# A change to a kernel

A Trainium2 kernel in raw Bass. Each change is traced through the code before it is run; then its result is given, and at the end why.

## The inputs

From the reference program:

~~~python
kernel_name = 'mk_gnn_ffn_d2_gnn_r8_8fb75c'
~~~

The reference program's inputs, by name, type and shape:

~~~text
x: float32 [1250, 512]
src: int32 [20000]
dst: int32 [20000]
edge_weight: float32 [20000]
L0_gnn_eps: float32 []
L0_gnn_W1: float32 [512, 1024]
L0_gnn_b1: float32 [1024]
L0_gnn_g1: float32 [1024]
L0_gnn_be1: float32 [1024]
L0_gnn_W2: float32 [1024, 512]
L0_gnn_b2: float32 [512]
L0_gnn_g2: float32 [512]
L0_gnn_be2: float32 [512]
L0_ffn_gate_w: float32 [1, 512, 8]
L0_ffn_experts: float32 [8, 512, 512]
L1_gnn_weight: float32 [512, 512]
L1_ffn_rw: float32 [7, 512]
L1_ffn_rb: float32 [7]
L1_ffn_w1: float32 [8, 512, 2048]
L1_ffn_b1: float32 [8, 2048]
L1_ffn_w2: float32 [8, 2048, 512]
L1_ffn_b2: float32 [8, 512]
~~~

## The kernel

This version passes the check below. Parts that the changes do not touch are left out, as marked.

~~~python
from contextlib import ExitStack
import numpy as np
import concourse.bass as bass
from concourse import mybir
F32 = mybir.dt.float32
F32R = mybir.dt.float32r
F16 = mybir.dt.float16
BF16 = mybir.dt.bfloat16
I32 = mybir.dt.int32
ACT = mybir.ActivationFunctionType
ALU = mybir.AluOpType
X = mybir.AxisListType.X
N = 1250
D = 512
TR = 125
NT = N // TR
# ... lines 17 to 27 left out
SLOTS = 2
# ... lines 29 to 37 left out
NE = 8
TOP = N // NE
PLACES = 160
NP = NE * PLACES
CH = PLACES // 2
NG = NP // 128
# ... lines 44 to 55 left out
DG_TOP, DG_STEP, DG_FIRST, DG_END = 0, 8, 16, 18
# ... lines 57 to 62 left out
C_SEL = C_W2K + NW
C_Q = C_SEL + 2 * SLOTS
C_G = C_Q + 128
C_TOKEN = C_G + NG
C_END = C_TOKEN + 2 * NT
def shape_constants():
# ... lines 69 to 83 left out
    c[:, C_SEL:C_Q] = (2 * p[:, None, None] + np.arange(2)[:, None] - np.arange(SLOTS)).reshape(128, 2 * SLOTS)
# ... lines 85 to 89 left out
    c[:, C_Q:C_G] = np.arange(128)
    c[:, C_G:C_TOKEN] = np.arange(NG)
    token = TR * np.arange(NT)[None] + p[:, None]
    c[:, C_TOKEN:] = np.stack([token // 128 * 128, token % 128], 2).reshape(128, 2 * NT)
    digits = np.zeros((128, DG_END), np.float32)
    tried = np.zeros((128, len(SHIFTS) + 1), np.float32)
    for r, s in enumerate(SHIFTS):
# ... lines 97 to 99 left out
        digits[:, DG_TOP + r] = np.where(used, TOP, 2 * N)
    for r in range(len(SHIFTS)):
        digits[:, DG_STEP + r] = (0 if r == HIGH - 1 else tried[:, r + 1]) - tried[:, r]
    digits[:, DG_FIRST] = tried[:, 0]
    digits[:, DG_FIRST + 1] = tried[:, HIGH]
    return c, digits
# ... lines 106 to 124 left out
class Steps:
    def __init__(self, semaphore):
        self.engine, self.semaphore, self.n = None, semaphore, 0
    def on(self, engine):
        self.engine = engine
        return self
    def mark(self, ins):
        ins.then_inc(self.semaphore, 1)
        self.n += 1
        return self.n
    def wait(self, n=None):
        self.engine.wait_ge(self.semaphore, self.n if n is None else n)
    def then(self, ins):
        n = self.mark(ins)
        self.wait()
        return n
# ... lines 141 to 145 left out
def phase_adjacency(nc, sem, g):
    RING = 3
    LOAD = 5
    room = Room(nc, g.scratch_at)
# ... lines 150 to 169 left out
    room = Room(nc, CUT_END)
# ... lines 171 to 177 left out
    at = Record()
# ... lines 179 to 208 left out
    later_loads = [
        (g.digits[:, :], g.bits_d), (g.eps0[:, :], g.gnn0_eps.partition_broadcast(128)),
# ... lines 211 to 247 left out
    with nc.Block() as block:
        @block.sync
        def _(sp):
# ... lines 251 to 253 left out
            sp.dma_start(g.edge_consts[:, :], g.consts_d[:, C_COL:C_Q]).then_inc(tables_loaded, 16)
# ... lines 255 to 262 left out
        def _(v):
            s = g.steps.on(v)
# ... lines 265 to 268 left out
            s.then(v.tensor_scalar(win_i[:, :], raw_i[:, 1, :], float(WIN_MUL), 0.0, ALU.mult, ALU.add))
# ... lines 270 to 278 left out
            s.then(v.tensor_scalar(scaled_i[:, :], raw_i[:, 0, :], float(SRC_MUL), float(16 << SRC_SHIFT),
                                   ALU.mult, ALU.add))
            s.then(v.tensor_single_scalar(high_i[:, :], scaled_i[:, :], SRC_SHIFT, ALU.logical_shift_right))
            s.mark(v.scalar_tensor_tensor(out=keylow[:, 1, :], in0=high_i[:, :], scalar=-float(TR),
                                          in1=raw_i[:, 0, :], op0=ALU.mult, op1=ALU.add))
            s.then(v.scalar_tensor_tensor(out=part_key[:, :], in0=win_i[:, :], scalar=float(KEY - WIN),
                                          in1=raw_i[:, 1, :], op0=ALU.mult, op1=ALU.add))
            at.keyed = s.mark(v.scalar_tensor_tensor(out=keylow[:, 0, :], in0=high_i[:, :], scalar=float(WIN),
# ... lines 287 to 290 left out
            s.then(v.tensor_scalar(meets1[:, :], ext[:, 0], g.rowno[0:NW, :], None, ALU.is_le))
# ... lines 292 to 299 left out
            s.then(v.tensor_scalar(lohi[:, 0:1], ends[:, 0:1], 256.0, float(NB - 1), ALU.add, ALU.min))
            at.diag = s.mark(v.tensor_scalar(diag[:, :], g.ident[0:NW, 0:NW], lohi[:, 0:1], None, ALU.mult))
            at.span = s.mark(v.scalar_tensor_tensor(out=span[:, :], in0=lohi[:, 1:2], scalar=-float(SLOTS),
# ... lines 303 to 305 left out
            at.chosen = s.mark(v.tensor_tensor(
                chosen[:, :, :, :].rearrange("q h u w -> q (h u) w"),
                g.psum[0:EQ, 2, 0:NW].unsqueeze(1).to_broadcast(shape),
                g.slot_at[0:EQ, :].unsqueeze(2).to_broadcast(shape), ALU.is_equal))
# ... lines 310 to 316 left out
            m, need = v.alloc_register("more_made_blocks"), v.alloc_register("more_used_needed")
# ... lines 318 to 323 left out
            for n in range(NSETS):
# ... lines 325 to 331 left out
                v.tensor_tensor(L[:, n % RING, 0:pairs], g.lows[0:EB, :].unsqueeze(1).to_broadcast(shape),
                                g.pair_low[:, windows, :].rearrange("p w u -> p (w u)").unsqueeze(2).to_broadcast(shape),
                                ALU.is_equal).then_inc(low_made, 1)
                if n == 0:
                    v.wait_ge(turned, KEY_PICKED)
                    s.then(v.tensor_tensor(g.pair_key[:, :, :].rearrange("p w u -> p u w"),
                                           picked(PICK_KEY).rearrange("p (u w) -> p u w", u=SLOTS),
                                           g.w2k[0:EB, :].unsqueeze(1).to_broadcast([EB, SLOTS, NW]), ALU.subtract))
# ... lines 340 to 342 left out
                v.tensor_tensor(E[:, n % RING, 0:pairs], g.columns[0:EB, :].unsqueeze(1).to_broadcast(shape),
                                g.pair_key[:, windows, :].rearrange("p w u -> p (w u)").unsqueeze(2).to_broadcast(shape),
                                ALU.is_equal).then_inc(column_made, 1)
                v.reg_mov(need, m)
                with v.Fori(0, extra[n % LOAD]) as k:
                    lo = load_first(v, first, n)
                    v.wait_ge(more_used, v.snap(need))
                    for j in range(pairs // SLOTS):
                        b = lo[j] + k
                        v.tensor_scalar(L_more[:, n % 2, j, :], g.lows[0:EB, :],
                                        g.by_block[:, 1, bass.ds(b + SLOTS, 1)], None, ALU.is_equal)
                        ins = v.tensor_scalar(E_more[:, n % 2, j, :], g.columns[0:EB, :],
                                              float(KEY * (n * SET + j + 1)),
                                              g.by_block[:, 0, bass.ds(b + SLOTS, 1)], ALU.add, ALU.is_equal)
                    ins.then_inc(more_made, 1)
                    v.reg_add(m, m, 1)
                    v.reg_add(need, m, 1)
# ... lines 360 to 388 left out
        def _(t):
            t.sem_inc(more_used, 2)
            t.sem_inc(drained, 2 * RING)
            t.wait_ge(g.steps.semaphore, at.spread)
# ... lines 393 to 397 left out
            t.wait_ge(g.steps.semaphore, at.keyed)
# ... lines 399 to 405 left out
            t.wait_ge(g.steps.semaphore, at.diag)
            t.matmul(g.psum[0:EQ, 2, 0:NW], g.ones[0:NW, 0:EQ], diag[:, :],
                     start=True, stop=True).then_inc(turned, 1)
            t.wait_ge(g.steps.semaphore, at.span)
            t.transpose(g.psum[0:1, ROWS, 0:NW], lohi[:, 0:1], g.ident[0:NW, 0:NW])
            t.transpose(g.psum[0:1, ROWS, NW:2 * NW], span[:, :], g.ident[0:NW, 0:NW]).then_inc(turned, 1)
            t.wait_ge(g.steps.semaphore, at.chosen)
# ... lines 413 to 417 left out
            t.wait_ge(g.steps.semaphore, at.blocks)
# ... lines 419 to 421 left out
            for n in range(NSETS):
# ... lines 423 to 429 left out
                if n in TILE_SET:
                    i = TILE_SET[n]
                    if i == 0:
                        t.wait_ge(g.steps.semaphore, at.vecs)
# ... lines 434 to 492 left out
        def _(a):
# ... lines 494 to 501 left out
            a.wait_ge(g.steps.semaphore, at.blocks)
# ... lines 503 to 597 left out
def phase_gnn0(nc, sem, g):
# ... lines 599 to 601 left out
    at = A1_END + A0_BYTES
# ... lines 603 to 608 left out
    room = Room(nc, A1_END + 2 * COLS)
# ... lines 610 to 654 left out
    with nc.Block() as block:
# ... lines 656 to 669 left out
        def _(q):
# ... lines 671 to 674 left out
            q.tensor_tensor(g.gate_part[:, :, :], by_tile, g.rstd[:, :].unsqueeze(2).to_broadcast(shape),
                            ALU.mult).then_inc(gate_step, 1)
            q.tensor_tensor(g.gate_base[:, :, :], g.shift[:, :].unsqueeze(2).to_broadcast(shape),
                            gate_sum.unsqueeze(1).to_broadcast(shape), ALU.mult).then_inc(gate_step, 1)
# ... lines 679 to 810 left out
        def _(v):
            s = g.steps.on(v)
# ... lines 813 to 877 left out
            for i in range(2):
                cut2(i)
            norm1(KH0 - 1)
            for i in range(2, len(order2)):
                cut2(i)
            for b, (lo, hi) in enumerate(BLOCKS):
                for d in range(KD):
                    v.wait_ge(m2_drained, KD * b + d + 1)
                    made = s.mark(v.bn_stats(bn.stats[:, d * 3 + b, :], g.yT[:, d, lo:hi]))
                    if b == 2 and d:
                        s.wait(made - 1 if d == 1 else made - 2)
                        s.mark(v.bn_aggr(bn.mv4[:, d - 1, :], bn.stats[:, 3 * d - 3:3 * d, :]))
            s.wait(made)
            s.then(v.bn_aggr(bn.mv4[:, KD - 1, :], bn.stats[:, 3 * KD - 3:3 * KD, :]))
            bn_scale_shift(v, s, g, m2_var, m2_dev, 1, bn.mv4[:, :, 0], bn.mv4[:, :, 1], g.b2v[:, :], g.g2v[:, :],
                           g.be2v[:, :], bn.scale[:, 0:KD], None,
                           [bn.a[:, 0:KD], bn.b[:, 0:KD], bn.c[:, 0:KD], bn.d[:, 0:KD]])
            v.tensor_tensor(bn.shift[:, 0:KD], bn.b[:, 0:KD], g.be2v[:, :], ALU.add).then_inc(m2_scaled, 1)
def turn_y(g):
    def produce(t, i, out):
        for d in range(KD):
            ins = t.transpose(out[:, d * 128:(d + 1) * 128], g.yT[:, d, i * TR:(i + 1) * TR], g.ident[:, :])
        return ins
    return produce
def project(g):
    def produce(t, i, out):
        c = slice(i * TR, (i + 1) * TR)
        for k in range(KD):
            ins = cut_products(t, out, (g.gthi[:, k, c], g.gtlo[:, k, c]),
                               (g.WThi[:, k, :], g.WTlo[:, k, :]), k == 0, k == KD - 1)
        return ins
    return produce
def turn_groups():
    return [(t, c, min(4, NT - c)) for t in range(NT) for c in range(t, NT, 4)]
TURNS = len(turn_groups())
TURNS_IN_SINKHORN = SINKHORN + 2
assert TURNS == TURNS_IN_SINKHORN + len(SHIFTS)
def turn_bank(i):
    return 2 * (i % 3) if i < TURNS_IN_SINKHORN else 5
def turn_tensor(t, g, turned, moved, i):
    r, c0, n = turn_groups()[i]
    if i >= TURNS_IN_SINKHORN:
        t.wait_ge(moved, 2 * i)
    elif i >= 3:
        t.wait_ge(moved, 2 * (i - 2))
    for j in range(n):
        t.transpose(g.psum[0:TR, turn_bank(i), j * TR:(j + 1) * TR],
                    g.A1T[0:TR, c0 + j, r * TR:(r + 1) * TR], g.ident[0:TR, 0:TR])
        ins = t.transpose(g.psum[0:TR, turn_bank(i) + 1, j * TR:(j + 1) * TR],
                          g.A1T[0:TR, r, (c0 + j) * TR:(c0 + j + 1) * TR], g.ident[0:TR, 0:TR])
    ins.then_inc(turned, 1)
def turn_scalar(a, g, turned, moved, i):
    r, c0, n = turn_groups()[i]
    a.wait_ge(turned, i + 1)
    a.activation(g.A1T[0:TR, r, c0 * TR:(c0 + n) * TR], g.psum[0:TR, turn_bank(i), 0:n * TR],
                 ACT.Copy).then_inc(moved, 1)
    a.wait_ge(moved, 2 * i + 1)
    a.activation(g.A1T[0:TR, c0:c0 + n, r * TR:(r + 1) * TR],
                 g.psum[0:TR, turn_bank(i) + 1, 0:n * TR].rearrange("p (c w) -> p c w", c=n),
                 ACT.Copy).then_inc(moved, 1)
def phase_route(nc, sem, g, produce, rows):
    room = Room(nc, g.route_at)
    gT = g.gT
    P16 = room("plan_sixteen_times", [TR, NT, NE, 16], F32)
    above_c = room("above_candidate", [128, N], F32)
    assert room.next <= g.route_end
    room = Room(nc, g.route_at2)
    gates = room("gates", [TR, NT, NE], F32)
    gate_shift = room("gate_shift", [TR, NT, NE], F32)
    tables = room("place_tables", [128, C_END - C_Q], F32)
    tables16 = room("place_tables_bf16", [128, C_TOKEN - C_Q], BF16)
    hot_place = room("place_onehot", [TR, NT, 128], BF16)
    hot_group = room("group_onehot", [TR, NT, NG], BF16)
    token_part = room("token_by_group", [TR, NT, NG, 2], BF16)
    token = room("token_of_place_f32", [128, NG], F32)
    place_i = room("place_i", [TR, NT], I32)
    digits_i = room("place_digits_i", [TR, 2, NT], I32)
    digits = room("place_digits", [TR, 2, NT], BF16)
    plan = room("plan", [TR, NT, NE], F32)
    rank, chosen = (room(name, [TR, NE, NT], F32) for name in ("rank", "chosen"))
# ... lines 958 to 963 stand in the diff
    rcol = small("rcol", [TR, NE], F32)
    rowsum = small("rowsum", [TR, NT], F32)
    rrow = small("rrow", [TR, NT], F32)
    bits = small("threshold_bits", [128, 1], I32)
    low_bits = small("threshold_low_bits", [128, 1], I32)
    cand = small("candidate_bits", [128, 1], I32)
    count = small("count", [128, 1], F32)
    enough = small("enough", [128, 1], BF16)
    diag = small("threshold_diag", [128, NE], F32)
    need = small("need", [TR, NE], F32)
    place = small("place", [TR, NT], F32)
    is_out = small("is_out", [TR, NT], F32)
    at = Record()
    at.tried = [None] * len(SHIFTS)
    produced = sem("c_produced")
    added = sem("c_added")
    stats = g.norm.next_rows()
    normed = sem("c_normed")
    gated = sem("r_gated")
    copied = sem("r_copied")
    to_sum = sem("r_to_sum")
    moved = sem("r_moved")
    to_count = sem("r_to_count")
    counted = sem("r_counted")
    back = sem("r_back")
    applied = sem("r_applied")
    turned_a = sem("r_turned_a")
# ... lines 991 to 996 stand in the diff
    by_expert = plan[:, :, :].rearrange("p t e -> p e t")
    def flat(ap):
        return ap.rearrange("p e t -> p (e t)")
    def make_bf16(v, s):
        for to, of in ((ident16, g.ident), (ones16, g.ones), (blk16, g.blk16)):
            s.mark(v.tensor_copy(to[:, :], of))
        s.mark(v.tensor_tensor(upto16[:, :], g.upto, g.ones, ALU.subtract))
        at.steps_made = s.mark(v.tensor_copy(step16[:, :], g.digits[:, DG_STEP:DG_END]))
    with nc.Block() as block:
        @block.vector
        def _(v):
            s = g.steps.on(v)
            lo, hi = BLOCKS[0]
            for d in range(KD // 2, KD):
                at.scaled = s.mark(v.tensor_scalar(g.yT[:, d, lo:hi], g.yT[:, d, lo:hi], g.bn.scale[:, d:d + 1],
                                                   g.bn.shift[:, d:d + 1], ALU.mult, ALU.add))
            for d in range(KD // 2, KD):
                s.wait(at.scaled - (KD - 1 - d))
                at.applied = s.mark(v.tensor_scalar(g.yT[:, d, lo:hi], g.yT[:, d, lo:hi], 0.0, None, ALU.max))
            make_bf16(v, s)
            norm = NormSteps(v, s, g, stats)
            for i in range(NT + NormSteps.LAG):
                if i < NT:
                    v.wait_ge(produced, i + 1)
                    v.tensor_tensor(g.x_rows[:, i, :], g.x_rows[:, i, :], g.psum[0:TR, i % 4, :],
                                    ALU.add).then_inc(added, 1)
                    v.wait_ge(added, i + 1)
                else:
                    if i == NT + 1:
                        v.wait_ge(moved, 1)
                        s.mark(v.tensor_tensor(gates[:, :, :], g.gate_base[:, :, :],
                                               g.psum[0:TR, 7, 0:NT * NE].rearrange("p (t e) -> p t e", t=NT), ALU.add))
                norm.step(i)
            def cut_rest(e, i):
                half = slice(i % 2 * 256, (i % 2 + 1) * 256)
                v.wait_ge(w_hi, KD * e + i // 2 + 1)
                v.tensor_tensor((g.ewlo0, g.ewlo1)[e][:, i // 2, half], g.eraw[:, e, i // 2, half],
                                (g.ewhi0, g.ewhi1)[e][:, i // 2, half].bitcast(F32), ALU.subtract).then_inc(w_lo, 1)
            shape = [TR, NT, NE]
            v.wait_ge(stats.ready, stats.after(NT - 1))
            s.wait()
            s.mark(v.tensor_tensor(gates[:, :, :], gates[:, :, :], g.rstd[:, :].unsqueeze(2).to_broadcast(shape),
                                   ALU.mult))
            s.then(v.tensor_tensor(gate_shift[:, :, :], g.shift[:, :].unsqueeze(2).to_broadcast(shape),
                                   g.x_gates[:, NT * NE:(NT + 1) * NE].unsqueeze(1).to_broadcast(shape), ALU.mult))
            s.then(v.tensor_tensor(gates[:, :, :], gates[:, :, :], gate_shift[:, :, :], ALU.add))
            s.then(v.tensor_scalar(plan[:, :, :], gates[:, :, :], FLOOR, None, ALU.max))
            for i in range(SINKHORN):
                v.tensor_reduce(colsum[:, :], by_expert, X, ALU.add).then_inc(to_sum, 1)
                cut_rest(0, i)
                v.wait_ge(moved, i + 2)
                s.then(v.reciprocal(rcol[:, :], g.psum[0:TR, 6, 0:NE]))
                s.then(v.tensor_tensor(plan[:, :, :], plan[:, :, :], rcol[:, :].unsqueeze(1).to_broadcast([TR, NT, NE]),
                                       ALU.mult))
                s.then(v.tensor_reduce(rowsum[:, :], plan[:, :, :], X, ALU.add))
                s.then(v.reciprocal(rrow[:, :], rowsum[:, :]))
                s.then(v.tensor_tensor(plan[:, :, :], plan[:, :, :], rrow[:, :].unsqueeze(2).to_broadcast([TR, NT, NE]),
                                       ALU.mult))
            at.planned = s.mark(v.tensor_copy(P16[:, :, :, :], plan[:, :, :].unsqueeze(3).to_broadcast(
                [TR, NT, NE, 16])))
            v.wait_ge(moved, SINKHORN + 2)
            for r, shift in enumerate(SHIFTS):
                if r:
                    v.wait_ge(counted, r)
                if r < HIGH:
                    at.tried[r] = s.then(v.tensor_copy(cand[:, :], g.psum[:, 7, 16:17]))
                else:
                    if r == HIGH:
                        s.mark(v.tensor_copy(bits[:, :], g.psum[:, 7, 16:17]))
                    at.tried[r] = s.then(v.tensor_copy(low_bits[:, :], g.psum[:, 7, 17:18]))
                    s.then(v.tensor_tensor(cand[:, :], bits[:, :], low_bits[:, :], ALU.bitwise_or))
                s.then(v.tensor_scalar(above_c[:, :].rearrange("p (b c) -> p b c", b=5), V, cand[:, :].bitcast(F32),
                                       0.0, ALU.is_ge, ALU.add, accum_out=count[:, :]))
                v.tensor_scalar(enough[:, :], count[:, :], g.digits[:, DG_TOP + r:DG_TOP + r + 1], float(2**shift),
                                ALU.is_ge, ALU.mult).then_inc(to_count, 1)
                cut_rest(1, r)
            v.wait_ge(counted, len(SHIFTS))
            s.then(v.tensor_copy(low_bits[:, :], g.psum[:, 7, 17:18]))
            s.then(v.tensor_tensor(bits[:, :], bits[:, :], low_bits[:, :], ALU.bitwise_or))
# ... lines 1076 to 1082 stand in the diff
                                   X, ALU.add))
# ... lines 1084 to 1126 stand in the diff
        @block.tensor
        def _(t):
            def gate_part(j):
                b, d = divmod(j, KD)
                lo, hi = BLOCKS[b]
                ins = t.matmul(g.psum[0:NE, 4 + b, 0:hi - lo], g.gate[:, d, :], g.yT[:, d, lo:hi],
                               start=d == 0, stop=d == KD - 1)
                if d == KD - 1:
                    ins.then_inc(gated, 1)
            def gate_turn(b):
                t.wait_ge(copied, b + 1)
                for i in ((0, 1, 2), (3, 4, 5), (6, 7, 8, 9))[b]:
                    ins = t.transpose(g.psum[0:TR, 7, i * NE:(i + 1) * NE], gT[:, i * TR:(i + 1) * TR],
                                      g.ident[0:NE, 0:NE])
                return ins
            for i in range(NT):
                if i == 0:
                    t.wait_ge(g.steps.semaphore, at.applied)
                    t.wait_ge(applied, 2)
                elif i in (3, 6):
                    t.wait_ge(applied, 2 + KD * (i // 3))
                if i >= 4:
                    t.wait_ge(added, i - 3)
                produce(t, i, g.psum[0:TR, i % 4, :]).then_inc(produced, 1)
                if 3 <= i < 9:
                    gate_part(2 * i - 6)
                    gate_part(2 * i - 5)
            gate_turn(0)
            gate_turn(1)
            gate_turn(2).then_inc(moved, 1)
            t.wait_ge(added, NT)
            turn_tensor(t, g, turned_a, moved_a, 0)
            for i in range(SINKHORN):
                t.wait_ge(to_sum, i + 1)
                t.matmul(g.psum[0:TR, 6, 0:NE], g.ones[0:TR, 0:TR], colsum[:, :], start=True,
                         stop=True).then_inc(moved, 1)
                turn_tensor(t, g, turned_a, moved_a, 1 + i)
            turn_tensor(t, g, turned_a, moved_a, 1 + SINKHORN)
            t.wait_ge(g.steps.semaphore, at.steps_made)
            for c in range(2):
                t.matmul(g.psum[:, 7, 16 + c:17 + c], ident16[:, :],
                         step16[:, DG_FIRST - DG_STEP + c:DG_FIRST - DG_STEP + c + 1], start=c == 0, stop=False,
                         skip_group_check=True)
            t.wait_ge(g.steps.semaphore, at.planned)
            t.wait_ge(moved_a, 2 * TURNS_IN_SINKHORN)
            for i in range(NT):
                ins = t.transpose(g.psum[:, i // 2, i % 2 * TR:(i % 2 + 1) * TR],
                                  P16[:, i, :, :].rearrange("p e c -> p (e c)"), g.ident[0:TR, 0:TR])
            ins.then_inc(moved, 1)
            for r in range(len(SHIFTS)):
                column = g.psum[:, 7, 16:17] if r < HIGH else g.psum[:, 7, 17:18]
                t.wait_ge(g.steps.semaphore, at.tried[r])
                t.matmul(column, ident16[:, :], step16[:, r:r + 1], start=False, stop=False, skip_group_check=True)
                turn_tensor(t, g, turned_a, moved_a, TURNS_IN_SINKHORN + r)
                t.wait_ge(to_count, r + 1)
                t.matmul(column, blk16[:, :], enough[:, :], start=False, stop=True,
                         skip_group_check=True).then_inc(counted, 1)
            def over_tokens(bank, weights, of):
                return t.matmul(g.psum[0:TR, bank, 0:NE * NT], weights[0:TR, 0:TR], flat(of[:, :, :]), start=True,
# ... lines 1186 to 1201 stand in the diff
        @block.scalar
        def _(a):
            def apply(b, d):
                lo, hi = BLOCKS[b]
                a.activation(g.yT[:, d, lo:hi], g.yT[:, d, lo:hi], ACT.Relu, bias=g.bn.shift[:, d:d + 1],
                             scale=g.bn.scale[:, d:d + 1]).then_inc(applied, 1)
            def cut_w(e, k):
                a.wait_ge(g.w_loaded[e], 16)
                a.activation((g.ewhi0, g.ewhi1)[e][:, k, :], g.eraw[:, e, k, :], ACT.Copy).then_inc(w_hi, 1)
            for d in range(KD // 2):
                apply(0, d)
            for d in range(KD):
                apply(1, d)
            for i in range(NT + 2):
                j = i - 2
                if i < NT:
                    deviation(a, g, stats, i)
                if i in (1, 2):
                    apply(2, 2 * i - 2)
                    apply(2, 2 * i - 1)
                if 0 <= j < NT:
                    a.wait_ge(stats.ready, stats.after(j))
                    norm_rows(a, g, rows, j).then_inc(normed, 1)
                if i in (3, 5, 7):
                    b = (i - 3) // 2
                    lo, hi = BLOCKS[b]
                    a.wait_ge(gated, b + 1)
                    a.activation(gT[:, lo:hi], g.psum[0:NE, 4 + b, 0:hi - lo], ACT.Copy).then_inc(copied, 1)
            for i in range(TURNS):
                turn_scalar(a, g, turned_a, moved_a, i)
                if i < 2 * KD:
                    cut_w(i // KD, i % KD)
        @block.gpsimd
# ... lines 1235 to 1240 stand in the diff
                sp.dma_start(g.eraw[:, e], g.experts[e].rearrange("(k p) d -> p k d", p=128)).then_inc(
                    g.w_loaded[e], 16)
            sp.dma_start(tables[:, :], g.consts_d[:, C_Q:C_END]).then_inc(tables_in, 16)
            for t in range(NT):
                sp.wait_ge(normed, t + 1)
                sp.dma_start(g.c_d[t * TR:(t + 1) * TR, :], g.c_rows[:, t, :]).then_inc(g.c_stored, 16)
            for e in range(2):
                sp.wait_ge(w_lo, len(SHIFTS) * (e + 1))
                sp.dma_start(g.eraw[:, e], g.experts[e + 2].rearrange("(k p) d -> p k d", p=128)).then_inc(
                    g.w_loaded[e], 16)
class Gather1:
    RING = 3
    EARLY = 3
    def __init__(self, sem, g):
        self.g = g
        self.hi_cut = sem("g1_hi")
        self.lo_cut = sem("g1_lo")
        self.used = sem("g1_used")
        self.summed = sem("g1_summed")
        self.t_hi = sem("g1_thi")
        self.t_lo = sem("g1_tlo")
        both = [(b, k) for k in range(NT - 2) for b in range(2)]
        self.order = both + [(b, k) for b in range(2) for k in (NT - 2, NT - 1)] + [(2, k) for k in range(NT)]
    def chunks_behind(self, k):
        return range(2 * k + 1, 2 * k + 3) if k >= 1 else ()
    def scalar_chunk(self, a, i):
        g, (b, k) = self.g, self.order[i]
        lo, hi = BLOCKS[b]
        if i >= self.RING:
            a.wait_ge(self.used, i - self.RING + 1)
        a.activation(g.a1hi[:, i % self.RING, 0:hi - lo], g.A1T[0:TR, k, lo:hi], ACT.Copy).then_inc(self.hi_cut, 1)
    def scalar_drain(self, a, b):
        g, (lo, hi) = self.g, BLOCKS[b]
        a.wait_ge(self.summed, b + 1)
        for d in range(KD):
            a.activation(g.gthi[:, d, lo:hi], g.psum[:, b % 2 * 4 + d, 0:hi - lo], ACT.Copy).then_inc(self.t_hi, 1)
    def scalar_rest(self, a):
        self.scalar_drain(a, 0)
        for i in range(2 * NT + 1, 3 * NT):
            if i == 2 * NT + 2:
                self.scalar_drain(a, 1)
            self.scalar_chunk(a, i)
    def vector_chunk(self, v, i):
        g, (b, k) = self.g, self.order[i]
        lo, hi = BLOCKS[b]
        v.wait_ge(self.hi_cut, i + 1)
        v.tensor_tensor(g.a1lo[:, i % self.RING, 0:hi - lo], g.A1T[0:TR, k, lo:hi],
                        g.a1hi[:, i % self.RING, 0:hi - lo].bitcast(F32), ALU.subtract).then_inc(self.lo_cut, 1)
    def vector_drain(self, v, b):
        g, (lo, hi) = self.g, BLOCKS[b]
        for d in range(KD):
            v.wait_ge(self.t_hi, b * KD + d + 1)
            v.tensor_tensor(g.gtlo[:, d, lo:hi], g.psum[:, b % 2 * 4 + d, 0:hi - lo],
                            g.gthi[:, d, lo:hi].bitcast(F32), ALU.subtract).then_inc(self.t_lo, 1)
    def vector_rest(self, v):
        self.vector_drain(v, 0)
        for i in range(2 * NT + 1, 3 * NT):
            if i == 2 * NT + 2:
                self.vector_drain(v, 1)
            self.vector_chunk(v, i)
    def tensor(self, t, rows_hi, rows_lo):
        g = self.g
        for i, (b, k) in enumerate(self.order):
            lo, hi = BLOCKS[b]
            moving = (g.a1hi[:, i % self.RING, 0:hi - lo], g.a1lo[:, i % self.RING, 0:hi - lo])
            def out(d):
                return g.psum[:, b % 2 * 4 + d, 0:hi - lo]
            def rows(part, d):
                return part[:, k, d * 128:(d + 1) * 128]
            if b == 2 and k == 0:
                t.wait_ge(self.t_lo, KD)
            t.wait_ge(self.lo_cut, i + 1)
            if i == 0:
                t.wait_ge(rows_hi, 1)
                for d in range(KD):
                    t.matmul(out(d), rows(g.r1hi, d), moving[0], start=True, stop=False)
                    t.matmul(out(d), rows(g.r1hi, d), moving[1], start=False, stop=False)
                t.wait_ge(rows_lo, 1)
                for d in range(KD):
                    ins = t.matmul(out(d), rows(g.r1lo, d), moving[0], start=False, stop=False)
# ... lines 1321 to 1329 left out
def phase_experts(nc, sem, g):
# ... lines 1331 to 1342 left out
    back = [sem(f"x_back{i}") for i in range(NG // 2 + 1)]
# ... lines 1344 to 1357 left out
    with nc.Block() as block:
        @block.gpsimd
        def _(q):
            q.wait_ge(g.c_stored, 16 * NT)
            for i in range(NG):
                q.indirect_dma_start(g.g_rows[:, i, :], None, g.c_d[:, :],
                                     bass.IndirectOffsetOnAxis(ap=g.token_of[:, i:i + 1], axis=0),
                                     bounds_check=N - 1, oob_is_err=False).then_inc(back[arrival(i)], 16)
            for i in range(4):
                q.wait_ge(stored[i], 16 * 4)
            q.wait_ge(x_lo, NG)
            for t in range(NT):
                q.indirect_dma_start(g.fetched_rows[:, t, :], None, g.results_d[:, :],
                                     bass.IndirectOffsetOnAxis(ap=g.place_from[:, t:t + 1], axis=0),
                                     bounds_check=NP - 1, oob_is_err=False).then_inc(fetched[fetch_of[t]], 16)
        @block.sync
        def _(sp):
            for c in range(2 * NE):
# ... lines 1376 to 1380 left out
                if c == NG:
                    sp.wait_ge(x_lo, NG)
# ... lines 1383 to 1386 left out
        def _(a):
# ... lines 1388 to 1397 left out
            for e in range(NE):
                if 1 <= e < NE - 1:
                    cut_w(e + 1)
                for h in range(2):
# ... lines 1402 to 1406 left out
                    if c + 2 < NG:
# ... lines 1408 to 1431 left out
        def _(v):
# ... lines 1433 to 1437 left out
            s = g.steps.on(v)
# ... lines 1439 to 1445 left out
            for e in range(NE):
                if 1 <= e < NE - 1:
                    cut_w(e + 1)
                for i in (2 * e + 2, 2 * e + 3):
                    if i < NG:
# ... lines 1451 to 1485 left out
        def _(t):
            def turn_x(i):
                t.wait_ge(back[arrival(i)], 16 if i < 2 else 32)
# ... lines 1489 to 1496 left out
            for e in range(NE):
# ... lines 1498 to 1500 left out
                for h in range(2):
# ... lines 1502 to 1511 left out
                    if c + 2 < NG:
# ... lines 1513 to 1525 left out
FORMS = 20
WFORMS = 18
def tree_buffers(nc, g, low, middle, high):
    room = Room(nc, low)
# ... lines 1530 to 1535 left out
    room.next = max(room.next, over.next)
# ... lines 1537 to 1545 left out
        at = room.next
        lo = room(f"w1_forms_lo{n}", [128, WFORMS, 128], F32R)
        return hi, lo, Room(nc, at)(f"w1_forms{n}", [128, WFORMS, 128], F32)
    room = Room(nc, middle)
# ... lines 1550 to 1557 left out
    room = Room(nc, high)
# ... lines 1559 to 1572 left out
def phase_tree(nc, sem, g, produce, rows):
# ... lines 1574 to 1607 left out
    active = sem("t_active")
# ... lines 1609 to 1668 left out
        for lo, hi in ((0, EVEN_ROWS), (EVEN_ROWS, TR)):
# ... lines 1670 to 1681 left out
    def form_high(i, j):
        half = FORMS // 2
        return g.xhi_first[:, i:j, :] if i < half else g.xhi_late[:, i - half:j - half, :]
    with nc.Block() as block:
# ... lines 1686 to 1721 left out
        def _(q):
# ... lines 1723 to 1758 left out
            q.tensor_tensor(g.pairs[:, :, :].rearrange("p t (n b) -> p t n b", n=2),
                            g.branch[:, :, :, 0:1].to_broadcast([TR, NT, 2, 2]), by_node[:, :, 1:3, :],
                            ALU.mult).then_inc(leaf_step, 1)
            q.wait_ge(leaf_step, 1)
            q.tensor_tensor(g.leaf[:, :, :].rearrange("p t (n b) -> p t n b", n=4),
                            g.pairs[:, :, :].unsqueeze(3).to_broadcast([TR, NT, 4, 2]), by_node[:, :, 3:7, :],
# ... lines 1765 to 1768 left out
        def _(a):
# ... lines 1770 to 1822 left out
            def gelu(G, which, b, j):
                to = slot_of(hid, G, b, j)
                a.wait_ge(mixed, summed(G, which))
                a.activation(to, to, ACT.Gelu, bias=bias(G, j)).then_inc(active, 1)
            def gelu_10(G):
                a.wait_ge(product, made(G, "A6"))
                wait_block_free(a, G, 2)
                a.activation(slot_of(hid, G, 2, 1), g.psum[:, B1, 0:width(2)], ACT.Gelu,
                             bias=bias(G, 1)).then_inc(active, 1)
            def high(G, b, j):
                a.wait_ge(active, activated(G, b, j))
# ... lines 1834 to 1840 left out
            def gelu_plain(b, j):
                a.wait_ge(opened, 2 * b + j + 1)
                a.activation(slot_of(hid, 0, b, j), g.psum[:, PLAIN_BANK[b][j], 0:width(b)], ACT.Gelu,
                             bias=bias(0, j)).then_inc(active, 1)
# ... lines 1845 to 1910 left out
        def _(t):
# ... lines 1912 to 1955 left out
            def first_layer(G):
# ... lines 1957 to 1963 left out
                if G == 1:
                    t.wait_ge(active, activated(0, 2, 0))
# ... lines 1966 to 1968 left out
                if G == 1:
                    t.wait_ge(active, activated(0, 2, 1))
# ... lines 1971 to 1973 left out
                if G > 1:
                    t.wait_ge(active, activated(G - 1, 2, 1))
# ... lines 1976 to 2041 left out
            t.wait_ge(active, activated(0, 0, 0))
# ... lines 2043 to 2045 left out
            t.wait_ge(active, activated(0, 0, 1))
# ... lines 2047 to 2062 left out
        def _(v):
# ... lines 2064 to 2172 left out
            s = g.steps.on(v)
# ... lines 2174 to 2314 left out
def gnn_ffn_kernel(nc, x, src, dst, edge_weight, gnn0_eps, gnn0_W1, gnn0_b1, gnn0_g1, gnn0_be1, gnn0_W2,
                   gnn0_b2, gnn0_g2, gnn0_be2, gate_w, experts, gnn1_weight, rw, rb, w1, b1, w2, b2,
                   consts_d, bits_d, out):
    with ExitStack() as ctx:
        def sem(name):
            return ctx.enter_context(nc.semaphore(name))
# ... lines 2321 to 2327 left out
        g.psum = ctx.enter_context(nc.psum_tensor("psum", [128, 8, 512], F32))
        g.x_loaded, g.W2_loaded = sem("x_loaded"), sem("W2_loaded")
        g.steps = Steps(sem("vector_steps"))
# ... lines 2331 to 2339 left out
        g.place0 = g.small[:, C_PLACE:C_PLACE + NE]
# ... lines 2341 to 2343 left out
        g.digits = keep("digits", [128, DG_END], F32)
# ... lines 2345 to 2359 left out
        g.token_of = keep("token_of_place", [128, NG], I32)
        g.place_from = keep("place_from", [TR, NT], I32)
# ... lines 2362 to 2381 left out
        room = Room(nc, REG)
        g.A1T = room("A1T", [128, NT, ND], F32)
        g.A0T = room("A0T", [128, NT, ND], BF16)
        g.edge_consts = room("edge_consts", [128, C_Q - C_COL], F32)
# ... lines 2386 to 2389 left out
        g.slot_at = g.edge_consts[:, C_SEL - C_COL:C_Q - C_COL]
# ... lines 2391 to 2399 left out
        room = Room(nc, CUT_END)
        g.thi = room("hT_hi", [128, KD, N], F32R)
        g.tlo = room("hT_lo", [128, KD, N], F32R)
        room = Room(nc, room.next + 32 + 2 * BW * 4 + 16)
# ... lines 2404 to 2410 left out
        room = Room(nc, A1_END)
# ... lines 2412 to 2418 left out
        room = Room(nc, g.y_at + COLS)
        g.gT = room("gates_T", [NE, N], F32)
        room = Room(nc, places_at)
        g.g_rows = room("rows_by_place", [128, NG, D], F32)
# ... lines 2423 to 2435 left out
        room = Room(nc, A1_END)
# ... lines 2437 to 2479 left out
~~~

## The check

Each version is built for the chip and then run in the instruction-level simulator with its race detector on. The run must end, and the outputs must be finite and agree with the reference within bounds. A version can fail by a data race, a semaphore race, a deadlock, NaN or inf, wrong values, a read of memory that it has not written, or a refusal by the build. The simulator fills memory that was never written with NaN and refuses most reads of bytes that still belong to an earlier tile.

## Change 1, to the kernel above

~~~diff
--- before.py
+++ after.py
@@ -958,6 +958,7 @@
     above, equal, active = (room(name, [TR, NE, NT], BF16) for name in ("above", "equal", "active"))
     ident16, ones16, upto16, blk16 = (room(name, [128, 128], BF16) for name in (
         "identity_bf16", "ones_bf16", "upto_bf16", "groups_bf16"))
+    place16 = room("first_places_bf16", [TR, NE, NT], BF16)
     step16 = room("digit_steps_bf16", [128, DG_END - DG_STEP], BF16)
     small = Room(nc, g.route_small)
     colsum = small("colsum", [TR, NE], F32)
@@ -991,6 +992,7 @@
     moved_a = sem("r_moved_a")
     tables_in = sem("r_tables_in")
     tables_cut = sem("r_tables_cut")
+    parted = sem("r_parted")
     w_hi = sem("r_w_hi")
     w_lo = sem("r_w_lo")
     V = g.psum[:, 0:5, 0:2 * TR]
@@ -1076,7 +1078,7 @@
             at.threshold = s.mark(v.tensor_scalar(diag[:, :], g.first16[:, :], bits[:, :].bitcast(F32), None, ALU.mult))
             v.wait_ge(back, 1)
             least = g.psum[0:TR, 7, 0:NE].unsqueeze(2).to_broadcast([TR, NE, NT])
-            s.mark(v.tensor_tensor(above[:, :, :], by_expert, least, ALU.is_gt))
+            at.above = s.mark(v.tensor_tensor(above[:, :, :], by_expert, least, ALU.is_gt))
             at.compared = s.mark(v.tensor_tensor(equal[:, :, :], by_expert, least, ALU.is_equal))
             v.wait_ge(back, 2)
             s.mark(v.tensor_reduce(need[:, :], g.psum[0:TR, 7, 0:NE * NT].rearrange("p (e t) -> p e t", e=NE),
@@ -1084,43 +1086,42 @@
             def running():
                 s.then(v.tensor_tensor_scan(flat(rank[:, :, :]), g.not_first_tile[0:TR, :],
                                             g.psum[0:TR, 6, 0:NE * NT], 0.0, ALU.mult, ALU.add))
-                s.then(v.tensor_tensor(flat(rank[:, :, :]), flat(rank[:, :, :]), g.psum[0:TR, 5, 0:NE * NT],
-                                       ALU.add))
-            running()
-            s.then(v.tensor_scalar(need[:, :], need[:, :], -1.0, float(TOP), ALU.mult, ALU.add))
+                return s.then(v.tensor_tensor(flat(rank[:, :, :]), flat(rank[:, :, :]),
+                                              g.psum[0:TR, 5, 0:NE * NT], ALU.add))
+            v.wait_ge(back, 3)
+            at.ranked = running()
             s.then(v.tensor_tensor(rank[:, :, :], rank[:, :, :], need[:, :].unsqueeze(2).to_broadcast([TR, NE, NT]),
-                                   ALU.is_le))
-            s.then(v.tensor_tensor(rank[:, :, :], rank[:, :, :], equal[:, :, :], ALU.mult))
+                                   ALU.add))
+            s.then(v.scalar_tensor_tensor(out=rank[:, :, :], in0=rank[:, :, :], scalar=float(TOP),
+                                          in1=equal[:, :, :], op0=ALU.is_le, op1=ALU.mult))
             s.then(v.tensor_tensor(chosen[:, :, :], above[:, :, :], rank[:, :, :], ALU.add))
             at.active = s.mark(v.scalar_tensor_tensor(out=active[:, :, :], in0=by_expert, scalar=0.5,
                                                       in1=chosen[:, :, :], op0=ALU.is_gt, op1=ALU.mult))
             s.then(v.tensor_reduce(is_out[:, :], chosen[:, :, :].rearrange("p e t -> p t e"), X, ALU.add))
             s.then(v.tensor_scalar(is_out[:, :], is_out[:, :], 1.0, None, ALU.add))
             s.then(v.reciprocal(is_out[:, :], is_out[:, :]))
-            v.wait_ge(back, 3)
+            v.wait_ge(back, 4)
             running()
-            s.then(v.tensor_tensor(rank[:, :, :], rank[:, :, :],
-                                   g.place0[0:TR, :].unsqueeze(2).to_broadcast([TR, NE, NT]), ALU.add))
             s.then(v.tensor_tensor(rank[:, :, :], rank[:, :, :], active[:, :, :], ALU.mult))
             s.then(v.tensor_reduce(place[:, :], rank[:, :, :].rearrange("p e t -> p t e"), X, ALU.max))
-            s.mark(v.tensor_scalar(g.place_from[:, :], place[:, :], -1.0, 0.0, ALU.add, ALU.max))
             s.then(v.tensor_scalar(place_i[:, :], place[:, :], -1.0, None, ALU.add))
             s.mark(v.tensor_single_scalar(digits_i[:, 0, :], place_i[:, :], 127, ALU.bitwise_and))
             s.then(v.tensor_single_scalar(digits_i[:, 1, :], place_i[:, :], 7, ALU.logical_shift_right))
             s.then(v.tensor_copy(digits[:, :, :], digits_i[:, :, :]))
             v.wait_ge(tables_cut, 1)
-            s.then(v.tensor_tensor(hot_group[:, :, :], digits[:, 1, :].unsqueeze(2).to_broadcast([TR, NT, NG]),
-                                   tables16[0:TR, C_G - C_Q:C_TOKEN - C_Q].unsqueeze(1).to_broadcast([TR, NT, NG]),
-                                   ALU.is_equal))
-            numbers = tables[0:TR, C_TOKEN - C_Q:].rearrange("p (t a) -> p t a", a=2)
-            s.mark(v.tensor_tensor(token_part[:, :, :, :], hot_group[:, :, :].unsqueeze(3).to_broadcast([TR, NT, NG, 2]),
-                                   numbers.unsqueeze(2).to_broadcast([TR, NT, NG, 2]), ALU.mult))
-            at.hot = s.mark(v.tensor_tensor(hot_place[:, :, :], digits[:, 0, :].unsqueeze(2).to_broadcast([TR, NT, 128]),
-                                            tables16[0:TR, 0:128].unsqueeze(1).to_broadcast([TR, NT, 128]),
-                                            ALU.is_equal))
+            at.grouped = s.mark(v.tensor_tensor(
+                hot_group[:, :, :], digits[:, 1, :].unsqueeze(2).to_broadcast([TR, NT, NG]),
+                tables16[0:TR, C_G - C_Q:C_TOKEN - C_Q].unsqueeze(1).to_broadcast([TR, NT, NG]), ALU.is_equal))
+            at.hot = []
+            for lo in (0, NT // 2):
+                half = [TR, NT // 2, 128]
+                at.hot.append(s.mark(v.tensor_tensor(
+                    hot_place[:, lo:lo + NT // 2, :], digits[:, 0, lo:lo + NT // 2].unsqueeze(2).to_broadcast(half),
+                    tables16[0:TR, 0:128].unsqueeze(1).to_broadcast(half), ALU.is_equal)))
+            s.mark(v.tensor_scalar(g.place_from[:, :], place[:, :], -1.0, 0.0, ALU.add, ALU.max))
             s.mark(v.scalar_tensor_tensor(out=g.share[:, :], in0=place[:, :], scalar=1.0, in1=is_out[:, :],
                                           op0=ALU.min, op1=ALU.mult))
-            v.wait_ge(back, 4)
+            v.wait_ge(back, 5)
             s.then(v.tensor_reduce(token[:, :], g.psum[:, 0, 0:2 * NG].rearrange("p (g a) -> p g a", a=2),
                                    X, ALU.add))
             s.mark(v.tensor_copy(g.token_of[:, :], token[:, :]))
@@ -1186,16 +1187,23 @@
                                 stop=True)
             t.wait_ge(g.steps.semaphore, at.threshold)
             t.matmul(g.psum[0:TR, 7, 0:NE], g.ones[:, 0:TR], diag[:, :], start=True, stop=True).then_inc(back, 1)
+            t.wait_ge(moved_a, 2 * TURNS)
+            t.wait_ge(g.steps.semaphore, at.above)
+            over_tokens(7, ones16, above).then_inc(back, 1)
             t.wait_ge(g.steps.semaphore, at.compared)
-            t.wait_ge(moved_a, 2 * TURNS)
-            over_tokens(7, ones16, above)
             over_tokens(6, ones16, equal)
             over_tokens(5, upto16, equal).then_inc(back, 1)
+            t.wait_ge(tables_cut, 2)
+            t.wait_ge(g.steps.semaphore, at.ranked)
+            t.matmul(g.psum[0:TR, 5, 0:NE * NT], ident16[0:TR, 0:TR], flat(place16[:, :, :]), start=True, stop=False)
             t.wait_ge(g.steps.semaphore, at.active)
             over_tokens(6, ones16, active)
-            over_tokens(5, upto16, active).then_inc(back, 1)
-            t.wait_ge(g.steps.semaphore, at.hot)
+            t.matmul(g.psum[0:TR, 5, 0:NE * NT], upto16[0:TR, 0:TR], flat(active[:, :, :]), start=False,
+                     stop=True).then_inc(back, 1)
+            t.wait_ge(parted, 1)
             for i in range(NT):
+                if i in (0, NT // 2):
+                    t.wait_ge(g.steps.semaphore, at.hot[i // (NT // 2)])
                 ins = t.matmul(g.psum[:, 0, 0:2 * NG], hot_place[:, i, :],
                                token_part[:, i, :, :].rearrange("p g a -> p (g a)"), start=i == 0, stop=i == NT - 1)
             ins.then_inc(back, 1)
@@ -1235,6 +1243,13 @@
         def _(q):
             q.wait_ge(tables_in, 16)
             q.tensor_copy(tables16[:, :], tables[:, 0:C_TOKEN - C_Q]).then_inc(tables_cut, 1)
+            q.tensor_copy(place16[:, :, :], g.place0[0:TR, :].unsqueeze(2).to_broadcast([TR, NE, NT])).then_inc(
+                tables_cut, 1)
+            q.wait_ge(tables_cut, 2)
+            numbers = tables[0:TR, C_TOKEN - C_Q:].rearrange("p (t a) -> p t a", a=2)
+            q.wait_ge(g.steps.semaphore, at.grouped)
+            q.tensor_tensor(token_part[:, :, :, :], hot_group[:, :, :].unsqueeze(3).to_broadcast([TR, NT, NG, 2]),
+                            numbers.unsqueeze(2).to_broadcast([TR, NT, NG, 2]), ALU.mult).then_inc(parted, 1)
         @block.sync
         def _(sp):
             for e in range(2):
~~~

### Trace

1. Inventory, in diff order.
 - Allocation: `place16` [TR, NE, NT] BF16, 160 bytes per partition, in the route_at2 room.
 - Semaphore: new `parted`.
 - Vector, compare: `above` now records `at.above`.
 - Vector, ranking: `running()` returns its step. There is a new `v.wait_ge(back, 3)`, and `need` is added with its sign unchanged. `is_le` TOP and the product with `equal` are fused. The second ranking waits back 4, and the `place0` add is gone.
 - Vector, tail: `place_from` moved later, `token_part` removed, `hot_group` recorded as `at.grouped`, `hot_place` in two halves, final wait back 5.
 - Tensor: bank 7 sum after `at.above` with its own `back` increment; banks 6 and 5 after `at.compared`; place matmul opens bank 5; bank 0 group waits `parted` and `at.hot[0/1]`.
 - Gpsimd: copy into `place16`, wait `tables_cut` 2, wait `at.grouped`, product into `token_part`, increment `parted`.

2. Count of `back`. Tensor increments: threshold 1, above sum 2, equal sums 3, active sums 4, token matmuls 5. Vector waits are 1, 2, 3, 4, 5 in that order. All increments come from TensorE matmuls, which complete in program order, so each wait is met by one particular increment. The counts agree.

3. Cycle check. Tensor waits `at.above`, which needs only back 1, then `at.compared`, also after back 1. `at.ranked` needs back 3, already issued. `at.active` follows `at.ranked` on Vector and needs nothing more from Tensor. `parted` needs `at.grouped`, which needs back 4 and `tables_cut` 1. Gpsimd's two copies depend only on `tables_in` and constants. The `at` fields are assigned in the vector function, printed first in the Block, before tensor and gpsimd use them. There is no cycle.

4. Operands. `place16` is written from `g.place0[0:TR, :]`, a slice of `g.small` that the old code read in this same phase; both are SBUF, so Gpsimd may touch them. The Gpsimd product reads `hot_group` (SBUF bf16) and `tables` (SBUF f32) and writes SBUF bf16. The place matmul is ident16[0:125, 0:125] against [125, 80] bf16, giving 80 fp32 columns in bank 5, inside one bank. `ident16` is marked by `make_bf16` before `at.steps_made`, which Tensor has waited for. All are legal.

5. Is the place offset exact in bf16? The definition of C_PLACE is left out. `upto16` is `g.upto - g.ones`, and `running()` adds it to tile totals scanned inclusively; if the rank is thus counted from 1, a zero `place` means no place, and `place - 1` suits an offset of e * 160 = 5e * 32. With 5e at most 35 that needs six bits, so 1120 survives bf16. On that reading the values hold, though the table line itself is not printed.

6. Accumulation in bank 5. First `start=True, stop=False` with the places, then `over_tokens(6, ones16, active)` in bank 6, then `upto16` by active with `start=False, stop=True` in bank 5. The start clears only bank 5 over the quadrants written, and both bank 5 matmuls cover the same 125 partitions and 80 columns. Bank 6's start does not touch it. The place matmul overwrites bank 5 after `at.ranked`, the step of the last Vector read of bank 5 (the add in `running()`). That write-after-read closes.

7. Arithmetic of the first ranking. Old: rank <= TOP - need. New: (rank + need) <= TOP, then times `equal`. These are small integers, so the result is the same. `need` is only marked by its reduce, but `running()`'s `s.then` waits for the latest count, which includes it, before `need` is read. Its bank 7 reduce runs after back 2.

8. Bank 7 now. Vector code:
 `v.wait_ge(back, 1)`
 `at.above = s.mark(v.tensor_tensor(above..., by_expert, least, ALU.is_gt))`
 `at.compared = s.mark(v.tensor_tensor(equal..., by_expert, least, ALU.is_equal))`
 with `least = g.psum[0:TR, 7, 0:NE]` broadcast. Both instructions read bank 7, columns 0 to 7, partitions 0 to 124. Say `at.above` is n; then `at.compared` is n+1.
 Tensor code:
 `t.wait_ge(moved_a, 2 * TURNS)`
 `t.wait_ge(g.steps.semaphore, at.above)`
 `over_tokens(7, ones16, above).then_inc(back, 1)`
 This writes `g.psum[0:TR, 7, 0:NE * NT]`, columns 0 to 79. Does anything delay it until `equal` has read `least`? The steps semaphore reaches n when `above` completes; `equal` is then only starting or running. The wait for n+1 stands after this matmul in Tensor's stream.

9. Could `moved_a` order it? That count comes from ScalarE's turn copies, and nothing in `turn_scalar` waits for Vector's compare. Could back 1 order it? That is the matmul producing `least`, before both reads. The old code waited `at.compared` before `over_tokens(7, ...)`; the new code does not. So columns 0 to 7 are overwritten with nothing ordering the write after the read by `equal`. The Trainium skill's PSUM page also makes a TensorE write and a VectorE read of one bank and quadrant a collision, even at other columns. Here the bytes themselves overlap.

10. Remaining places. Vector waits `tables_cut` 1, which the first Gpsimd copy (`tables16`) meets; Tensor waits 2 before reading `place16`. Both increments are on one engine's queue, in the order of these counts. `token_part` is complete at `parted` 1. `hot_place` halves: i = 0 waits at.hot[0], i = 5 waits at.hot[1], i = 9 lies in the second half. Gpsimd's read of `hot_group` is ordered by `at.grouped`, and nothing printed rewrites it. `place_from` reads `place`, unchanged since its reduce. Bank 0 is written after `V` was last read for counting, with many steps between. These close.

11. Weighing. Build legality, counts and waits look sound; growth is 160 bytes. The fault is the bank 7 sum, released by `at.above` while `equal` still reads `least`. No schedule has a wait ordering the pair, so the race detector should report it whatever the timing. Damaged `equal` values would be a consequence met later. The forecast is a data race on PSUM bank 7.

Verdict before the run: it fails with a data race (chance of passing: 4 in 100).

### Result

The version failed with a data race.

~~~text
PsumBankConflict: PSUM bank conflict (core 0): PE WRITE(psum) and the earlier DVE READ(psum) both use PSUM bank 7, partitions 0-31, and nothing orders them: the earlier instruction is DVE instruction #684 and engine PE is only synchronized with DVE instructions through #683.
Prior Instruction I-7746 : DVE TensorTensor out=[dt.bfloat16@equal_7408_set:[[80, 125], [1, 80]]] in=[dt.float32@plan_7404_set:[[80, 125], [1, 8], [8, 10]], dt.float32@psum_set+3584:[[4096, 125], [1, 8], [0, 10]]] op=AluOpType.is_equal  update:S[vector_steps]++1
Current Instruction I-8063 :  PE Matmult wait:S[vector_steps]>=246 out=[dt.float32@psum_set+3584:[[4096, 125], [1, 80]]] in=[dt.bfloat16@above_7407_set:[[80, 125], [1, 80]], dt.bfloat16@ones_bf16_7411_set:[[128, 125], [1, 125]]] start_tensor_calc=True stop_tensor_calc=True tile_size=(128, 128) tile_position=(0, 0)  update:S[r_back]++1
~~~

## Trying a fix

Steps 8 and 9 found this. DVE instruction #684 is the `equal` compare reading bank 7. The PE matmul into bank 7 waits only `vector_steps` >= 246, which is `at.above` and covers DVE through #683. The matmul must wait for `at.compared`.

~~~diff
--- before.py
+++ after.py
@@ -1189,7 +1189,6 @@
             t.matmul(g.psum[0:TR, 7, 0:NE], g.ones[:, 0:TR], diag[:, :], start=True, stop=True).then_inc(back, 1)
             t.wait_ge(moved_a, 2 * TURNS)
-            t.wait_ge(g.steps.semaphore, at.above)
+            t.wait_ge(g.steps.semaphore, at.compared)
             over_tokens(7, ones16, above).then_inc(back, 1)
-            t.wait_ge(g.steps.semaphore, at.compared)
             over_tokens(6, ones16, equal)
             over_tokens(5, upto16, equal).then_inc(back, 1)
~~~

The count `at.compared` covers both reads of `least` and both bf16 tables, so the bank 7 write and the later sums over `equal` are ordered. Vector needs only `back` 1 to reach it, so no cycle arises, and the five `back` increments stay. The separate bank 7 release and the place matmul remain. What could still show is a hidden fault: the left-out line of `C_PLACE` must give offsets exact in bf16, and the `place16` room must not overlap live bytes. Chance of passing: 90 in 100.

The patched version passed the check.

The pass confirms the wait on `at.compared`, and the place lines, whose `C_PLACE` definition and room the forecast left open, hold on the check's inputs; it was not run on a chip. The patch cures the fault and gives up the overlap of the bank 7 sum with the `equal` compare. "The matmul must wait for `at.compared`" is too strong: writing the sum and reading `need` in a bank of `V` already read out, such as bank 4, would also separate the pair.

## Why change 1 failed

The rule is the Trainium skill's, on its PSUM page: guard PSUM by bank and quadrant, against readers of the old contents as well as for the matmul's operand. Before the change, `t.wait_ge(g.steps.semaphore, at.compared)` stood ahead of this matmul and covered both compares.

A chip would be exposed too. That page gives a TensorE write and a VectorE read overlapping on one bank and quadrant as `PSUM_COLLISION`, with wrong data read; here columns 0 to 7 are also overwritten. Not run on a chip.

The trace in hindsight. The forecast was right. Steps 8 and 9 decided it and hold: they set `at.above` against `at.compared` and ruled out `moved_a` and the first `back` increment as orderings. Step 5 rests on a left-out definition of `C_PLACE`, and its offset of e * 160 is a guess. The patched version passes with the same `place16` lines, which settles for the simulator that their values serve, along with the bank 5 accumulation, the Gpsimd product and the split `hot_place` waits.

To carry over. When a PSUM write is moved to an earlier wait, list every earlier access by another engine to that bank in the quadrants written, including reads of its old contents, and check that the new wait or some other ordering puts the write after each of them, not just after the producer of the matmul's operand.
